# A change to a kernel

A Trainium2 kernel in raw Bass. Each change is traced through the code before it is run; then its result is given, and at the end why.

## The inputs

From the reference program:

~~~python
kernel_name = 'mk_xattn_ffn_d1_seqx_r8_f20e63'
_drawn_inputs = setup_inputs
def setup_inputs(seed: int=0):
    np.random.seed(seed)
    _w = jnp.asarray
    def _rec_inputs():
        import jax
        import jax.numpy as jnp
        _rk = jax.random.key(seed)
        x = -0.0002928 + 1 * jax.random.normal(jax.random.fold_in(_rk, 1), (16, 128, 256), jnp.float32)
        _lenS = 128 - jax.random.randint(jax.random.fold_in(_rk, 7), (16,), 0, max(1, 128 // 4) + 1, jnp.int32)
        _lenS2 = 128 - jax.random.randint(jax.random.fold_in(_rk, 8), (16,), 0, max(1, 128 // 4) + 1, jnp.int32)
        fside_S2_0 = -0.00337071 + 1.01897 * jax.random.normal(jax.random.fold_in(_rk, 11), (128,), jnp.float32)
        _ctx_2048P = jax.random.normal(jax.random.fold_in(_rk, 12), (16, 16, 256), jnp.float32)
        _ctx_2048c = jax.random.dirichlet(jax.random.fold_in(_rk, 512), 0.3 * jnp.ones((16,), jnp.float32), (16, 128))
        _ctx_2048t = jnp.einsum('bsk,bkd->bsd', _ctx_2048c, _ctx_2048P)
        _ctx_2048t = _ctx_2048t * jax.lax.rsqrt(jnp.mean(jnp.square(_ctx_2048t)) + 1e-12) * 0.953939
        ctx_2048 = 0.000675642 + 1.00031 * (_ctx_2048t + 0.3 * jax.random.normal(jax.random.fold_in(_rk, 612), (16, 128, 256), jnp.float32))
        return (x, fside_S2_0, ctx_2048)
    x, fside_S2_0, ctx_2048 = _rec_inputs()
    def _L0_xattn_setup():
        import jax, jax.numpy as jnp
        import numpy as np
        key = jax.random.key(seed)
        ks = jax.random.split(key, 5)
        B, D, L, NH = (2, 128, 256, 8)
        H = D // NH
        return {'v': jax.random.normal(ks[0], (B, D, L), jnp.float32), 'k': jax.random.normal(ks[1], (H, L), jnp.float32) * 0.1, 'bias': jax.random.normal(ks[2], (D,), jnp.float32), 'x1': jax.random.normal(ks[3], (B, D, L), jnp.float32), 'x2': jax.random.normal(ks[4], (B, D, L), jnp.float32), 'num_heads': NH}
    _L0_xattn_all = _L0_xattn_setup()
    _L0_xattn_in = {k: v for k, v in _L0_xattn_all.items() if k in ('k',)}
    del _L0_xattn_all
    def _L0_ffn_setup():
        import jax, jax.numpy as jnp
        import numpy as np
        E, TOPK, H, I = (8, 2, 256, 512)
        SOFTCAP = 30.0
        key = jax.random.key(seed)
        ks = jax.random.split(key, 5)
        s = 1.0 / np.sqrt(H)
        si = 1.0 / np.sqrt(I)
        return {'hidden_states': jax.random.normal(ks[0], (4, 256, H), jnp.float32), 'w_gate': jax.random.normal(ks[1], (H, E), jnp.float32) * s, 'w1': jax.random.normal(ks[2], (E, H, I), jnp.float32) * s, 'w3': jax.random.normal(ks[3], (E, H, I), jnp.float32) * s, 'w2': jax.random.normal(ks[4], (E, I, H), jnp.float32) * si}
    _L0_ffn_all = _L0_ffn_setup()
    _L0_ffn_in = {k: v for k, v in _L0_ffn_all.items() if k in ('w_gate', 'w1', 'w3', 'w2')}
    del _L0_ffn_all
    return {'x': x, 'fside_S2_0': fside_S2_0, 'ctx_2048': ctx_2048, 'L0_xattn_k': _L0_xattn_in['k'], 'L0_ffn_w_gate': _L0_ffn_in['w_gate'], 'L0_ffn_w1': _L0_ffn_in['w1'], 'L0_ffn_w3': _L0_ffn_in['w3'], 'L0_ffn_w2': _L0_ffn_in['w2']}
def setup_inputs(seed=0):
    import zlib
    import numpy as np
    out = dict(_drawn_inputs(seed))
    spreads = {}
    factors = {}
    for name, (base, spread) in spreads.items():
        noise = np.random.default_rng([zlib.crc32(name.encode()), seed]).standard_normal(out[name].shape)
        drawn = base * np.exp(spread * noise) if base else spread * noise
        out[name] = jnp.asarray(drawn.astype(out[name].dtype))
    for name, factor in factors.items():
        out[name] = (out[name] * factor).astype(out[name].dtype)
    return out
~~~

## The kernel

This version passes the check below. Parts that the changes do not touch are left out, as marked.

~~~python
from contextlib import ExitStack
import concourse.bass as bass
from concourse import mybir
P = 128
F32 = mybir.dt.float32
F32R = mybir.dt.float32r
I32 = mybir.dt.int32
ALU = mybir.AluOpType
ACT = mybir.ActivationFunctionType
AX = mybir.AxisListType
LN_EPS = 1e-5
SOFTCAP = 30.0
TOPK = 2
def xattn_ffn_kernel(nc, x, fside, ctx, k, w_gate, w1, w3, w2, out):
    B, D, L = x.shape
    H = k.shape[0]
    NH = D // H
    E = w_gate.shape[1]
    INNER = w1.shape[2]
    LB = L // P
    KB = INNER // P
    TOKENS = B * D
    CAP = TOKENS + P
    TILES = (TOPK * TOKENS + E * (P - 1)) // P
    SPARE = TILES - TOPK * TOKENS // P
    ROW = L + 2
    W_COL, ID_COL = L, L + 1
    CH = 512 // P
    NC = NH // CH
    assert B * NH == P and LB == 2 and NC == 2 and KB * P == 512 and H % 2 == 0
    kpad = nc.dram_tensor("kpad", (H, P + L), F32, kind="Internal").ap()
    regions = nc.dram_tensor("regions", (E * CAP + SPARE * P, ROW), F32, kind="Internal").ap()
    out_rows = out.rearrange("b d l -> (b d) l")
    def head_rows(t, h):
        return bass.AP(tensor=t.tensor, offset=h * (NH * L), ap=[[D * L, B], [L, NH], [1, L]])
    with ExitStack() as es:
        def sb(name, shape, dt=F32, scope=es):
            return scope.enter_context(nc.sbuf_tensor(name, shape, dt))
        def sem(name):
            return es.enter_context(nc.semaphore(name))
        def sems(name, n=2):
            return [sem(f"{name}{i}") for i in range(n)]
        ident = sb("ident", [P, P])
        ones = sb("ones", [P, P])
        earlier = sb("earlier", [P, P])
# ... lines 46 to 51 left out
        region = sb("region", [P, E])
# ... lines 53 to 67 left out
        flip = sb("flip", [P, P])
# ... lines 69 to 75 left out
        skip = sb("skip", [P, L])
        xn = sb("xn", [P, 2, L])
        st2 = sb("st2", [P, 2, 6])
        mv2 = sb("mv2", [P, 2, 2])
        ve2 = sb("ve2", [P, 2, 1])
# ... lines 81 to 86 left out
        tmax = sb("tmax", [P, 2])
        nbias = sb("nbias", [P, 2])
        ex = sb("ex", [P, 2, E])
        esum = sb("esum", [P, 2])
        rsum = sb("rsum", [P, 2])
        prob = sb("prob", [P, 2, E])
        best = sb("best", [P, 2, 8])
        best_at = sb("best_at", [P, 2, 8], mybir.dt.uint32)
# ... lines 95 to 99 left out
        pos = sb("pos", [P, 2, E])
        hpos = sb("hpos", [P, 2, TOPK, E])
        destf = sb("destf", [P, 2, TOPK])
        dest = sb("dest", [P, 4, TOPK], I32)
# ... lines 104 to 129 left out
            hank = sb("hank", [P, H, L], scope=mixing)
# ... lines 131 to 133 left out
            xr = sb("xr", [P, 4, L], scope=mixing)
            cr = sb("cr", [P, 4, L], scope=mixing)
            xhat = sb("xhat", [P, 2, L], scope=mixing)
            u = sb("u", [P, 2, L], scope=mixing)
            toep = sb("toep", [P, 2, L], scope=mixing)
            mixT = sb("mixT", [P, 2, LB, P], scope=mixing)
            base = sb("base", [P, 2, L], scope=mixing)
# ... lines 141 to 143 left out
        bank = [es.enter_context(nc.psum_tensor(f"bank{i}", [P, 512], F32)) for i in range(8)]
        conv_bank = [[bank[2 * m + c] for c in range(NC)] for m in range(LB)]
        vc_bank = bank[4]
        mix_bank = bank[5]
        skip_bank = bank[6]
# ... lines 149 to 163 left out
        s_diag = sem("s_diag")
        s_toepps = sem("s_toepps")
        s_toep = sem("s_toep")
        s_x, s_c = sems("s_x", 4), sems("s_c", 4)
        s_sum1, s_nm1, s_ssq1, s_ve1 = sem("s_sum1"), sem("s_nm1"), sem("s_ssq1"), sem("s_ve1")
        s_rstd1, s_nmr1, s_xhat = sem("s_rstd1"), sem("s_nmr1"), sem("s_xhat")
        s_st2 = sem("s_st2")
        s_u = sem("s_u")
        s_smat = sem("s_smat")
        s_vcps = sem("s_vcps")
        s_vcT = sem("s_vcT")
# ... lines 175 to 177 left out
        s_mixT = sem("s_mixT")
        s_mixps = sem("s_mixps")
        s_skps = sem("s_skps")
        s_skip, s_base = sem("s_skip"), sem("s_base")
        s_xn, s_mv2, s_rstd2, s_mv2a = sem("s_xn"), sem("s_mv2"), sem("s_rstd2"), sem("s_mv2a")
# ... lines 183 to 186 left out
        s_tmax, s_nb, s_ex = sem("s_tmax"), sem("s_nb"), sem("s_ex")
        s_rsum, s_prob = sem("s_rsum"), sem("s_prob")
        s_best, s_best_at, s_best_f = sem("s_best"), sem("s_best_at"), sem("s_best_f")
        s_hot, s_mask = sem("s_hot"), sem("s_mask")
        s_wt, s_msum_a, s_msum, s_rankps = sem("s_wt"), sem("s_msum_a"), sem("s_msum"), sem("s_rankps")
        s_pos, s_hpos, s_destf, s_dest = sem("s_pos"), sem("s_hpos"), sem("s_destf"), sem("s_dest")
# ... lines 193 to 209 left out
        TABLE_STEPS = 14
        def after(eng, s, n):
            if not (isinstance(n, int) and n <= 0):
                eng.wait_ge(s, n)
        def wait_apart(eng, *waits):
            for s, n in waits:
                eng.wait_ge(s, n)
            eng.sem_inc(s_apart[eng.engine], 1)
        def loads(eng, pair, n, q):
            after(eng, pair[q], (n - q) * 8 + 16)
        def scattered(eng, h, h4):
            if not (isinstance(h, int) and h < 0):
                eng.wait_ge(s_scat[h4], (h - h4) * 8 + 32)
        def steps(eng, step, lags, count, unroll=2):
            top = max(lags)
            lo = -(-max(top + 1, 2) // unroll) * unroll
            hi = lo + (count - lo) // unroll * unroll
            def live(t):
                return [0 <= t - g < count for g in lags]
            for t in range(lo):
                step(t, t % unroll, live(t))
            with eng.Fori(lo // unroll, hi // unroll) as i:
                for r in range(unroll):
                    step(i * unroll + r, r, [True] * len(lags))
            for t in range(hi, count + top):
                step(t, t % unroll, live(t))
        NORM, PREPARE, CONVOLVE, TO_ROWS, ROUTE, PLACE, SEND = range(7)
        def landed(eng, ring, h, h4):
            eng.wait_ge(ring[h4], (h - h4) * 4 + 16)
        def fill_behind(eng, part):
            eng.wait_ge(s_tab, 1)
            for e in range(part, E, 2):
                at = eng.value_load(fill_at[0:1, e:e + 1], min_val=e * CAP, max_val=e * CAP + TOKENS)
                eng.dma_start(regions[bass.ds(at, P), :], filler[:, :]).then_inc(s_fill[part], 16)
        CHUNKS = 2 * E
        def high_chunks(act, chunks):
            for n in chunks:
                act.activation(W13h[:, n // 2, n % 2], W13[:, n // 2, n % 2], ACT.Copy).then_inc(s_high, 1)
        def low_chunks(eng, chunks):
            for n in chunks:
                eng.wait_ge(s_high, n + 1)
                eng.tensor_tensor(W13l[:, n // 2, n % 2], W13[:, n // 2, n % 2], W13h[:, n // 2, n % 2].bitcast(F32),
                                  ALU.subtract).then_inc(s_low, 1)
        block = es.enter_context(nc.Block())
        @block.sync
        def _(sp):
            def load_x(h, q):
                after(sp, s_base, h - 3)
                after(sp, s_vcps, h - 3)
                sp.dma_start(xr[:, q, :], head_rows(x, h)).then_inc(s_x[q], 16)
                sp.dma_start(cr[:, q, :], head_rows(ctx, h)).then_inc(s_c[q], 16)
# ... lines 261 to 269 left out
            for n in range(4):
                sp.dma_start(hank[:, n * (H // 4):(n + 1) * (H // 4), :], bass.AP(
                    tensor=kpad.tensor, offset=n * (H // 4) * (P + L) + 1,
                    ap=[[1, P], [P + L, H // 4], [1, L]])).then_inc(s_diag, 16)
                if n == 0:
                    sp.wait_ge(s_diag, 16)
            def load_weights(e, part):
                if part == 0:
                    sp.dma_start(W13[:, bass.ds(e, 1), 0].rearrange("p e c n -> p (e c) n"), bass.AP(
                        tensor=w1.tensor, offset=e * (L * INNER),
                        ap=[[INNER, P], [P * INNER, LB], [1, INNER]])).then_inc(s_w, 16)
                else:
                    sp.dma_start(W13[:, bass.ds(e, 1), 1].rearrange("p e c n -> p (e c) n"), bass.AP(
                        tensor=w3.tensor, offset=e * (L * INNER),
                        ap=[[INNER, P], [P * INNER, LB], [1, INNER]])).then_inc(s_w, 16)
                    sp.dma_start(W2[:, bass.ds(e, 1)].rearrange("p e c n -> p (e c) n"), bass.AP(
                        tensor=w2.tensor, offset=e * (L * INNER),
                        ap=[[L, P], [P * L, KB], [1, L]])).then_inc(s_w, 16)
            def step(t, q, live):
                norm, to_rows = live
                if norm:
                    if not (isinstance(t, int) and t == 0):
                        load_x(t, q)
                    load_weights((t - q % 2) // 2, q % 2)
                if to_rows:
                    h, r = t - TO_ROWS, (q - TO_ROWS) % 2
                    sp.wait_ge(s_xn, h + 1)
                    sp.dma_start(head_rows(out, h), xn[:, r, :]).then_inc(s_xst[r], 16)
            steps(sp, step, [NORM, TO_ROWS], H, 4)
# ... lines 299 to 305 left out
            def tile(s, q, live):
                at = sp.value_load(tile_row[0:1, bass.ds(s, 1)], min_val=0, max_val=E * CAP + (SPARE - 1) * P)
                after(sp, s_meta, s - 1)
                after(sp, s_xTps, s - 1)
                sp.dma_start(xin[:, q, :], regions[bass.ds(at, P), :]).then_inc(s_xin[q], 16)
            steps(sp, tile, [0], TILES)
            for q in range(2):
                sp.wait_ge(s_add[q], (TILES + 1 - q) // 2 * 16)
        @block.gpsimd
        def _(pool):
# ... lines 316 to 342 left out
            LOW_AT = {H + 1: (0, 1), H + 2: (7,), H + 3: (8,), H + 5: (9, 10)}
            def step(t, q4, live):
# ... lines 345 to 347 left out
                def products(h, m):
                    pool.wait_ge(s_vcT, h + 1)
                    after(pool, s_conv, (h - 1) * LB * NC)
                    v = vcT[:, (q4 - PREPARE) % 4, 0, m, :].rearrange("p (b i) -> p i b", i=NH)
                    c = vcT[:, (q4 - PREPARE) % 4, 1, m, :].rearrange("p (b j) -> p b j", j=NH)
                    pool.tensor_tensor(kv[:, r, m],
                                       v.unsqueeze(3).to_broadcast([P, NH, B, NH]),
                                       c.unsqueeze(1).to_broadcast([P, NH, B, NH]),
                                       ALU.mult).then_inc(s_kv, 1)
                if prepare:
                    products(t - PREPARE, 0)
# ... lines 359 to 368 left out
                if send:
# ... lines 370 to 372 left out
                    pool.tensor_copy(rows[:, h4, :, ID_COL],
                                     out_row[:, bass.ds(h, 1)].to_broadcast([P, TOPK])).then_inc(s_id, 1)
                    wait_apart(pool, (s_id, h + 1), (s_dest, routed), (s_wt, routed), (s_rowB, h + 1))
                    for c in range(TOPK):
                        pool.indirect_dma_start(
# ... lines 378 to 385 left out
            def tile(s, q4, live):
                q = q4 % 2
                added = [] if isinstance(s, int) and s == 0 else [(s_add[1 - q], (s - 1 - (1 - q)) * 8 + 16)]
                wait_apart(pool, (s_ys, s + 1), (s_meta, s + 1), *added)
                pool.indirect_dma_start(
                    out=out_rows, out_offset=bass.IndirectOffsetOnAxis(ap=idx[q4][:, :], axis=0),
                    in_=ys[q][:, :], in_offset=None, bounds_check=TOKENS - 1, oob_is_err=False,
                    compute_op=ALU.add).then_inc(s_add[q], 16)
            steps(pool, tile, [0], TILES, 4)
        @block.scalar
        def _(act):
# ... lines 397 to 400 left out
            act.wait_ge(s_bias_ps, 1)
            act.activation(bias_pp[:, :], mix_bank[:, 0:H], ACT.Copy).then_inc(s_bias_pp, 1)
            act.wait_ge(s_bias_pp, 1)
            act.wait_ge(s_consts, 3)
            def step(t, q4, live):
# ... lines 406 to 408 left out
                if prepare:
                    h = t - PREPARE
                    act.wait_ge(s_vcps, h + 1)
                    after(act, s_z, (h - 3) * LB * NC)
                    act.activation(vcT[:, (q4 - PREPARE) % 4].rearrange("p a m t -> p (a m t)"), vc_bank[:, :], ACT.Copy).then_inc(s_vcT, 1)
                if gate:
                    h = t - ROUTE
                    act.wait_ge(s_xT2ps, h + 1)
                    after(act, s_logit, h - 1)
                    act.activation(xT2[:, q].rearrange("p m t -> p (m t)"), gate_bank[:, 0:L], ACT.Copy).then_inc(s_xT2, 1)
                    act.wait_ge(s_rowA, h + 1)
                    act.activation(rows[:, q4, 1, 0:L], rows[:, q4, 0, 0:L], ACT.Copy).then_inc(s_rowB, 1)
                if isinstance(t, int) and t == H + 3:
                    act.wait_ge(s_mixT, H * LB)
                    high_chunks(act, range(8, 9))
                if norm:
                    h = t
                    landed(act, s_x, h, q4)
                    act.activation(junk[:, :], xr[:, q4, :], ACT.Copy, accum_out=sum1[:, q, :]).then_inc(s_sum1, 1)
                    act.wait_ge(s_sum1, h + 1)
                    act.activation(nm1[:, q, :], sum1[:, q, :], ACT.Copy, scale=-1.0 / L).then_inc(s_nm1, 1)
                if gate:
                    h = t - ROUTE
                    act.wait_ge(s_logit, h + 1)
                    act.activation(th[:, q, :], gate_bank[:, L:L + E], ACT.Tanh, scale=1.0 / SOFTCAP).then_inc(s_th, 1)
                if isinstance(t, int) and t >= H:
                    if t == H:
                        act.wait_ge(s_w, 3 * E * 16)
                        act.wait_ge(s_toepps, H // 2)
                        high_chunks(act, range(0, 2))
                    if t == H + 1:
                        act.wait_ge(s_toepps, H)
                        high_chunks(act, range(2, 4))
                    if t == H + 2:
                        act.wait_ge(s_conv, H * LB * NC)
                        high_chunks(act, range(4, 8))
                if norm:
# ... lines 446 to 449 left out
                    act.wait_ge(s_ssq1, h + 1)
                    act.activation(ve1[:, q, :], ssq1[:, q, :], ACT.Copy, bias=LN_EPS, scale=1.0 / L).then_inc(s_ve1, 1)
                if prepare:
                    h = t - PREPARE
                    after(act, s_skps, h - 1)
                    act.activation(skip_mat[:, r, :], same_b[:, :, :].rearrange("p b j -> p (b j)"), ACT.Copy,
                                   scale=bias_pp[:, bass.ds(h, 1)]).then_inc(s_smat, 1)
                if gate and q == 1:
                    h = t - ROUTE
# ... lines 459 to 462 left out
                if norm:
                    h = t
                    act.wait_ge(s_rstd1, h + 1)
                    act.activation(nmr1[:, q, :], nm1[:, q, :], ACT.Copy, scale=rstd1[:, q, :]).then_inc(s_nmr1, 1)
                    act.wait_ge(s_nmr1, h + 1)
                    after(act, s_vcps, h - 1)
                    after(act, s_u, h - 1)
                    act.activation(xhat[:, q, :], xr[:, q4, :], ACT.Identity, bias=nmr1[:, q, :],
                                   scale=rstd1[:, q, :]).then_inc(s_xhat, 1)
                if to_rows:
                    h, h4 = t - TO_ROWS, (q4 - TO_ROWS) % 4
                    act.wait_ge(s_mv2, h + 1)
                    act.activation(nm2[:, r, :], mv2[:, r, 0:1], ACT.Copy, scale=-1.0).then_inc(s_nm2, 1)
                if to_rows:
                    h, h4 = t - TO_ROWS, (q4 - TO_ROWS) % 4
                    act.wait_ge(s_nm2, h + 1)
                    act.wait_ge(s_rstd2, h + 1)
                    act.activation(nmr2[:, r, :], nm2[:, r, :], ACT.Copy, scale=rstd2[:, r, :]).then_inc(s_nmr2, 1)
                    act.wait_ge(s_nmr2, h + 1)
                    act.wait_ge(s_xn, h + 1)
                    scattered(act, h - 4, h4)
                    act.activation(rows[:, h4, 0, 0:L], xn[:, r, :], ACT.Identity, bias=nmr2[:, r, :],
                                   scale=rstd2[:, r, :]).then_inc(s_rowA, 1)
                if prepare:
                    h = t - PREPARE
                    act.wait_ge(s_toepps, h + 1)
                    after(act, s_conv, (h - 1) * LB * NC)
                    act.activation(toep[:, r, :], skip_bank[:, L:2 * L], ACT.Copy).then_inc(s_toep, 1)
            steps(act, step, [NORM, PREPARE, TO_ROWS, ROUTE], H, 4)
            act.activation(silu0[:, :], neg_half[:, :], ACT.Silu)
            act.wait_ge(s_base, H)
            act.wait_ge(s_mixps, H)
            act.wait_ge(s_u, H)
            high_chunks(act, range(9, CHUNKS))
            fill_behind(act, 1)
            def tile(s, q4, live):
                q = q4 % 2
                now_x, now_h, now_y = live
                if now_x:
                    act.wait_ge(s_xTps, s + 1)
                    after(act, s_h3, s - 1)
                    after(act, s_xTl, s - 1)
                    act.activation(xTh[:, q].rearrange("p m t -> p (m t)"), xT_bank[:, 0:L], ACT.Copy).then_inc(s_xT, 1)
                if now_h:
                    n, r = s - 1, 1 - q
# ... lines 508 to 520 left out
        def _(dve):
            dve.memset(kin[:, 0:P], 0.0).then_inc(s_kzero, 1)
            dve.wait_ge(s_consts, 3)
            dve.tensor_copy(region[:, :], region_i[:, :]).then_inc(s_setup, 1)
            dve.tensor_copy(expert[:, :], expert_i[:, :]).then_inc(s_setup, 1)
            dve.tensor_copy(head_f[:, :], head_i[:, :]).then_inc(s_setup, 1)
# ... lines 527 to 533 left out
            dve.scalar_tensor_tensor(row0[:, :], pid_bf[:, :], float(D - NH), pid_f[:, :], ALU.mult,
                                     ALU.add).then_inc(s_setup, 1)
            dve.wait_ge(s_setup, 8)
            dve.tensor_scalar(out_row[:, :], head_f[:, :], row0[:, :], None, ALU.add).then_inc(s_setup, 1)
            def z_bank(h, h4, m, c):
                n = (m * NC + c)
                dve.wait_ge(s_conv, h * (LB * NC) + n + 1)
                cb = vcT[:, h4, 1, m, :].rearrange("p (b i) -> p i b", i=NH)[:, c * CH:(c + 1) * CH, :]
                dve.tensor_tensor(z[:, m, c * CH:(c + 1) * CH, :].rearrange("p i (b j) -> p i b j", b=B),
                                  conv_bank[m][c][:, :].rearrange("p (i b j) -> p i b j", i=CH, b=B),
                                  cb.unsqueeze(3).to_broadcast([P, CH, B, NH]), ALU.mult).then_inc(s_z, 1)
            def sum_i(h, q, m):
                dve.wait_ge(s_z, h * (LB * NC) + (m + 1) * NC)
                after(dve, s_mixps, h - 1)
                dve.tensor_reduce(mixT[:, q, m, :], z[:, m, :, :].rearrange("p i t -> p t i"), AX.X,
                                  ALU.add).then_inc(s_mixT, 1)
            LOW_AT = {H + 1: (2,), H + 2: range(3, 7)}
            def step(t, q4, live):
                prepare, convolve, to_rows, route, place = live
                q = q4 % 2
                r = 1 - q
                route = route and q == 1
                place = place and q == 0
                if to_rows:
                    z_bank(t - TO_ROWS, (q4 - TO_ROWS) % 4, 1, 1)
                if place:
                    h, a = t - PLACE, (q4 - PLACE) % 4 // 2
                    dve.wait_ge(s_mask, h + 1)
                    dve.tensor_tensor(msum_a[:, :], msum[:, a, :], mask[:, 0, :], ALU.add).then_inc(s_msum_a, 2)
                if to_rows:
                    sum_i(t - TO_ROWS, r, 1)
                if place:
                    h, a = t - PLACE, (q4 - PLACE) % 4 // 2
                    dve.wait_ge(s_msum_a, h + 1)
                    dve.tensor_tensor(msum[:, 1 - a, :], msum_a[:, :], mask[:, 1, :], ALU.add).then_inc(s_msum, 2)
                if prepare:
                    h, h4 = t - PREPARE, (q4 - PREPARE) % 4
                    dve.wait_ge(s_xhat, h + 1)
                    landed(dve, s_c, h, h4)
                    after(dve, s_skps, h - 1)
                    dve.tensor_tensor(u[:, r, :], xhat[:, r, :], cr[:, h4, :], ALU.mult).then_inc(s_u, 1)
                if convolve:
                    z_bank(t - CONVOLVE, (q4 - CONVOLVE) % 4, 0, 0)
                if place:
                    h = t - PLACE
                    dve.wait_ge(s_rankps, h + 1)
                    dve.tensor_tensor(pos[:, :, :], mix_bank[:, L:L + 2 * E].rearrange("p (a e) -> p a e", a=2),
                                      region[:, :].unsqueeze(1).to_broadcast([P, 2, E]), ALU.add).then_inc(s_pos, 2)
                if route:
                    h = t - ROUTE
                    dve.wait_ge(s_th, h + 1)
                    dve.tensor_reduce(tmax[:, :], th[:, :, :], AX.X, ALU.max).then_inc(s_tmax, 2)
                if to_rows:
                    h = t - TO_ROWS
                    dve.wait_ge(s_mixps, h + 1)
                    dve.wait_ge(s_base, h + 1)
                    after(dve, s_rowA, h - 1)
                    if not (isinstance(h, int) and h < 2):
                        loads(dve, s_xst, h - 2, r)
                    dve.tensor_tensor(xn[:, r, :], mix_bank[:, 0:L], base[:, r, :], ALU.add).then_inc(s_xn, 1)
                if place:
                    h = t - PLACE
                    dve.wait_ge(s_pos, h + 1)
                    dve.tensor_tensor(hpos[:, :, :, :], hot[:, :, :, :],
                                      pos[:, :, :].unsqueeze(2).to_broadcast([P, 2, TOPK, E]),
                                      ALU.mult).then_inc(s_hpos, 2)
                if route:
                    h = t - ROUTE
                    dve.wait_ge(s_tmax, h + 1)
                    dve.tensor_scalar(nbias[:, :], tmax[:, :], -SOFTCAP, None, ALU.mult).then_inc(s_nb, 2)
                if to_rows:
                    h = t - TO_ROWS
                    dve.wait_ge(s_xn, h + 1)
                    dve.bn_stats(st2[:, r, :], xn[:, r, :]).then_inc(s_st2, 1)
                if place:
                    h = t - PLACE
                    dve.wait_ge(s_hpos, h + 1)
                    dve.tensor_reduce(destf[:, :, :], hpos[:, :, :, :], AX.X, ALU.add).then_inc(s_destf, 2)
                if convolve:
                    z_bank(t - CONVOLVE, (q4 - CONVOLVE) % 4, 0, 1)
                if place:
                    h, h4 = t - PLACE, (q4 - PLACE) % 4
                    dve.wait_ge(s_destf, h + 1)
                    dve.tensor_copy(dest[:, h4 - 1:h4 + 1, :], destf[:, :, :]).then_inc(s_dest, 2)
                if route:
                    h = t - ROUTE
                    dve.wait_ge(s_ex, h + 1)
                    dve.reciprocal(rsum[:, :], esum[:, :]).then_inc(s_rsum, 2)
                if to_rows:
                    h = t - TO_ROWS
                    wait_apart(dve, (s_st2, h + 1))
                    dve.bn_aggr(mv2[:, r, :], st2[:, r, :]).then_inc(s_mv2, 1)
                if route:
                    h = t - ROUTE
                    dve.wait_ge(s_rsum, h + 1)
                    dve.tensor_tensor(prob[:, :, :], ex[:, :, :], rsum[:, :].unsqueeze(2).to_broadcast([P, 2, E]),
                                      ALU.mult).then_inc(s_prob, 2)
                if to_rows:
                    h = t - TO_ROWS
                    dve.wait_ge(s_mv2, h + 1)
                    dve.tensor_scalar(ve2[:, r, :], mv2[:, r, 1:2], LN_EPS, None, ALU.add).then_inc(s_mv2a, 1)
                if isinstance(t, int):
                    low_chunks(dve, LOW_AT.get(t, ()))
                if convolve:
                    h, h4 = t - CONVOLVE, (q4 - CONVOLVE) % 4
                    landed(dve, s_x, h, h4)
                    dve.wait_ge(s_skps, h + 1)
                    dve.wait_ge(s_toep, h + 1)
                    dve.tensor_tensor(skip[:, :], skip_bank[:, 0:L], cr[:, h4, :], ALU.mult).then_inc(s_skip, 1)
                if route:
                    h = t - ROUTE
                    wait_apart(dve, (s_prob, h + 1))
                    for a in range(2):
                        dve.max(best[:, a, :], prob[:, a, :]).then_inc(s_best, 1)
                if convolve:
                    h, h4 = t - CONVOLVE, (q4 - CONVOLVE) % 4
                    dve.wait_ge(s_skip, h + 1)
                    dve.tensor_tensor(base[:, q, :], skip[:, :], xr[:, h4, :], ALU.add).then_inc(s_base, 1)
                if route:
                    h = t - ROUTE
                    wait_apart(dve, (s_best, h + 1))
                    for a in range(2):
                        dve.max_index(best_at[:, a, :], best[:, a, :], prob[:, a, :]).then_inc(s_best_at, 1)
                if convolve:
                    sum_i(t - CONVOLVE, q, 0)
                if route:
                    h = t - ROUTE
                    dve.wait_ge(s_best_at, h + 1)
                    dve.tensor_copy(best_f[:, :, :], best_at[:, :, 0:TOPK]).then_inc(s_best_f, 2)
                if route:
                    h = t - ROUTE
                    dve.wait_ge(s_best_f, h + 1)
                    dve.tensor_tensor(hot[:, :, :, :], best_f[:, :, :].unsqueeze(3).to_broadcast([P, 2, TOPK, E]),
                                      expert[:, :].unsqueeze(1).unsqueeze(1).to_broadcast([P, 2, TOPK, E]),
                                      ALU.is_equal).then_inc(s_hot, 2)
                    dve.tensor_copy(rows[:, q4 - 1:q4 + 1, :, W_COL], best[:, :, 0:TOPK]).then_inc(s_wt, 2)
                if convolve:
                    z_bank(t - CONVOLVE, (q4 - CONVOLVE) % 4, 1, 0)
                if route:
                    h = t - ROUTE
                    dve.wait_ge(s_hot, h + 1)
                    after(dve, s_rankps, h - 1)
                    dve.tensor_tensor(mask[:, :, :], hot[:, :, 0, :], hot[:, :, 1, :], ALU.add).then_inc(s_mask, 2)
            steps(dve, step, [PREPARE, CONVOLVE, TO_ROWS, ROUTE, PLACE], H, 4)
            chain = [0]
            def link(ins):
                ins.then_inc(s_tab, 1)
                chain[0] += 1
                dve.wait_ge(s_tab, chain[0])
            dve.wait_ge(s_cnt, 1)
            cnt = skip_bank[0:1, 0:E]
            link(dve.tensor_tensor(fill_at[:, :], cnt, region[0:1, :], ALU.add))
            link(dve.tensor_scalar(nt_i[:, :], cnt, float(P - 1), None, ALU.add))
            link(dve.tensor_scalar(nt_s[:, :], nt_i[:, :], P.bit_length() - 1, None, ALU.logical_shift_right))
            link(dve.tensor_copy(nt[:, :], nt_s[:, :]))
            link(dve.tensor_tensor_scan(upto[:, :], one_row[:, :], nt[:, :], 0.0, ALU.mult, ALU.add))
            link(dve.tensor_tensor(past[:, :, :], tile_f[:, :].unsqueeze(2).to_broadcast([1, TILES, E]),
                                   upto[:, :].unsqueeze(1).to_broadcast([1, TILES, E]), ALU.is_ge))
            link(dve.tensor_tensor(past_nt[:, :, :], past[:, :, :],
                                   nt[:, :].unsqueeze(1).to_broadcast([1, TILES, E]), ALU.mult))
            link(dve.tensor_reduce(eid[:, :], past[:, :, :], AX.X, ALU.add))
            link(dve.tensor_reduce(first[:, :], past_nt[:, :, :], AX.X, ALU.add))
            link(dve.tensor_scalar(tile_expert[:, :], eid[:, :], float(E - 1), None, ALU.min))
            link(dve.tensor_tensor(inside[:, :], tile_f[:, :], first[:, :], ALU.subtract))
# ... lines 698 to 702 left out
            def tile(s, q4, live):
# ... lines 704 to 722 left out
                if now_h:
# ... lines 724 to 726 left out
                    after(dve, s_gTps, n - 1)
                    dve.tensor_tensor(gated[:, r, :], act1[:, r, :], h3_bank[r][:, :], ALU.mult).then_inc(s_gated, 1)
            steps(dve, tile, [0, 1, 2], TILES, 4)
        @block.tensor
        def _(pe):
            pe.wait_ge(s_consts, 3)
            pe.wait_ge(s_bias, 16)
            pe.transpose(mix_bank[:, 0:H], bias_rows[:, :, :].rearrange("h b i -> h (b i)"),
                         ident[0:H, 0:H]).then_inc(s_bias_ps, 1)
            pe.wait_ge(s_wg, 16)
            pe.wait_ge(s_bias_pp, 1)
            def conv(h, q, m, c):
                after(pe, s_z, (h - 1) * (LB * NC) + m * NC + c + 1)
                for n in range(m + 1):
                    mm = pe.matmul(conv_bank[m][c][:, :],
                                   toep[:, q, (m - n) * P:(m - n + 1) * P],
                                   kv[:, q, n, c * CH:(c + 1) * CH].rearrange("p i b j -> p (i b j)"),
                                   start=(n == 0), stop=(n == m))
                mm.then_inc(s_conv, 1)
            def step(t, q4, live):
                prepare, convolve, to_rows, gate, place = live
                q = q4 % 2
                r = 1 - q
                place = place and q == 0
                if prepare:
                    h, h4 = t - PREPARE, (q4 - PREPARE) % 4
                    pe.wait_ge(s_xhat, h + 1)
                    landed(pe, s_c, h, h4)
                    after(pe, s_vcT, h)
                    for a, src in ((0, xhat[:, r, :]), (1, cr[:, h4, :])):
                        for m in range(LB):
                            mm = pe.transpose(vc_bank[:, (a * LB + m) * P:(a * LB + m + 1) * P],
                                              src[:, m * P:(m + 1) * P], ident[:, :])
                    mm.then_inc(s_vcps, 1)
                if gate:
                    h, h4 = t - ROUTE, (q4 - ROUTE) % 4
                    pe.wait_ge(s_rowA, h + 1)
                    after(pe, s_th, h)
                    for m in range(LB):
                        mm = pe.transpose(gate_bank[:, m * P:(m + 1) * P], rows[:, h4, 0, m * P:(m + 1) * P], ident[:, :])
                    mm.then_inc(s_xT2ps, 1)
                if convolve:
                    h = t - CONVOLVE
                    pe.wait_ge(s_kv, (h + 1) * LB)
                    pe.wait_ge(s_toep, h + 1)
                    conv(h, q, 0, 0)
                if gate:
                    h = t - ROUTE
                    pe.wait_ge(s_xT2, h + 1)
                    for m in range(LB):
                        mm = pe.matmul(gate_bank[:, L:L + E], xT2[:, q, m, :], wg[:, m, :],
                                       start=(m == 0), stop=(m == LB - 1))
                    mm.then_inc(s_logit, 1)
                if place:
                    h, a = t - PLACE, (q4 - PLACE) % 4 // 2
                    pe.wait_ge(s_mask, h + 1)
                    after(pe, s_msum, h - 1)
                    pe.wait_ge(s_xn, h + 2 if gate else h + 1)
                    both = mix_bank[:, L:L + 2 * E].rearrange("p (a e) -> p a e", a=2)
                    pe.matmul(both, earlier[:, :], mask[:, :, :], start=True, stop=False)
                    pe.matmul(both, ones[:, :], msum[:, a, :].unsqueeze(1).to_broadcast([P, 2, E]), start=False, stop=False)
                    pe.matmul(mix_bank[:, L + E:L + 2 * E], ones[:, :], mask[:, 0, :], start=False,
                              stop=True).then_inc(s_rankps, 2)
                if convolve:
                    conv(t - CONVOLVE, q, 0, 1)
                if to_rows:
                    h = t - TO_ROWS
                    pe.wait_ge(s_mixT, (h + 1) * LB)
                    after(pe, s_xn, h)
                    after(pe, s_pos, h - 1 - q)
                    for m in range(LB):
                        mm = pe.transpose(mix_bank[:, m * P:(m + 1) * P], mixT[:, r, m, :], ident[:, :])
                    mm.then_inc(s_mixps, 1)
                if convolve:
                    conv(t - CONVOLVE, q, 1, 0)
                    conv(t - CONVOLVE, q, 1, 1)
                if prepare:
                    h = t - PREPARE
                    pe.wait_ge(s_u, h + 1)
                    after(pe, s_skip, h)
                    pe.wait_ge(s_smat, h + 1)
                    pe.matmul(skip_bank[:, 0:L], skip_mat[:, r, :], u[:, r, :], start=True, stop=True).then_inc(s_skps, 1)
                    after(pe, s_toep, h)
                    if isinstance(h, int) and h < 4:
                        pe.wait_ge(s_diag, 16 if h == 0 else 4 * 16)
                    pe.matmul(skip_bank[:, L:2 * L], flip[:, :], hank[:, bass.ds(h, 1), :].rearrange("p a l -> p (a l)"),
                              start=True, stop=True).then_inc(s_toepps, 1)
            steps(pe, step, [PREPARE, CONVOLVE, TO_ROWS, ROUTE, PLACE], H, 4)
            pe.wait_ge(s_msum, H)
            pe.wait_ge(s_pos, H)
            pe.matmul(skip_bank[:, 0:E], ones[:, :], msum[:, H // 2 % 2, :], start=True, stop=True).then_inc(s_cnt, 1)
            pe.wait_ge(s_w, 3 * E * 16)
            pe.wait_ge(s_low, CHUNKS)
            pe.wait_ge(s_tab, TABLE_STEPS)
            pe.wait_ge(s_z, H * LB * NC)
            def products(out, r, e, which):
                for m in range(LB):
                    high = W13h[:, bass.ds(e, 1), which, m, :]
                    low = W13l[:, bass.ds(e, 1), which, m, :]
                    for x_part, w_part in ((xTh, high), (xTh, low), (xTl, high)):
                        mm = pe.matmul(out, x_part[:, r, m, :], w_part,
                                       start=(m == 0 and w_part is high and x_part is xTh),
                                       stop=(m == LB - 1 and x_part is xTl))
                return mm
            def tile(s, q4, live):
                q = q4 % 2
                now_x, now_h, now_y = live
                if now_x:
                    loads(pe, s_xin, s, q)
                    after(pe, s_xTl, s)
                    for m in range(LB):
                        mm = pe.transpose(xT_bank[:, m * P:(m + 1) * P], xin[:, q, m * P:(m + 1) * P], ident[:, :])
                    mm.then_inc(s_xTps, 1)
                if now_h:
                    n, r = s - 1, 1 - q
# ... lines 842 to 846 left out
                if now_y:
# ... lines 848 to 850 left out
                    for m in range(KB):
                        mm = pe.transpose(gT_bank[:, m * P:(m + 1) * P], gated[:, q, m * P:(m + 1) * P], ident[:, :])
                    mm.then_inc(s_gTps, 1)
                if now_h:
                    n, r = s - 1, 1 - q
                    after(pe, s_gated, n - 1)
                    products(h3_bank[r][:, :], r, e, 1).then_inc(s_h3, 1)
                if now_y:
# ... lines 859 to 862 left out
                    for m in range(KB):
                        mm = pe.matmul(y_bank[q][:, 0:L], gT[:, q, m, :],
                                       W2[:, bass.ds(e, 1), m, :], start=(m == 0), stop=(m == KB - 1))
                    mm.then_inc(s_y, 1)
            steps(pe, tile, [0, 1, 2], TILES, 4)
_INS = ['x', 'fside_S2_0', 'ctx_2048', 'L0_xattn_k', 'L0_ffn_w_gate', 'L0_ffn_w1', 'L0_ffn_w3', 'L0_ffn_w2']
_OUTS = [((16, 128, 256), 'float32')]
def kernel(**inputs):
# ... lines 871 to 876 left out
    for name in _INS:
        a = _np.ascontiguousarray(inputs[name])
        arrays[f"in_{name}_dram"] = a
        args.append(nc.dram_tensor(f"in_{name}_dram", a.shape, _mybir.dt.from_np(a.dtype), kind="ExternalInput").ap())
    for i, (shape, dtype) in enumerate(_OUTS):
        dt = _mybir.dt.from_np(_np.dtype(dtype))
        args.append(nc.dram_tensor(f"out_{i}_dram", shape, dt, kind="ExternalOutput").ap())
# ... lines 884 to 888 left out
~~~

## The check

Each version is built for the chip and then run in the instruction-level simulator with its race detector on. The run must end, and the outputs must be finite and agree with the reference within bounds. A version can fail by a data race, a semaphore race, a deadlock, NaN or inf, wrong values, a read of memory that it has not written, or a refusal by the build. The simulator fills memory that was never written with NaN and refuses most reads of bytes that still belong to an earlier tile.

## Change 1, to the kernel above

~~~diff
--- before.py
+++ after.py
@@ -574,11 +574,6 @@
                     dve.tensor_tensor(u[:, r, :], xhat[:, r, :], cr[:, h4, :], ALU.mult).then_inc(s_u, 1)
                 if convolve:
                     z_bank(t - CONVOLVE, (q4 - CONVOLVE) % 4, 0, 0)
-                if place:
-                    h = t - PLACE
-                    dve.wait_ge(s_rankps, h + 1)
-                    dve.tensor_tensor(pos[:, :, :], mix_bank[:, L:L + 2 * E].rearrange("p (a e) -> p a e", a=2),
-                                      region[:, :].unsqueeze(1).to_broadcast([P, 2, E]), ALU.add).then_inc(s_pos, 2)
                 if route:
                     h = t - ROUTE
                     dve.wait_ge(s_th, h + 1)
@@ -591,6 +586,62 @@
                     if not (isinstance(h, int) and h < 2):
                         loads(dve, s_xst, h - 2, r)
                     dve.tensor_tensor(xn[:, r, :], mix_bank[:, 0:L], base[:, r, :], ALU.add).then_inc(s_xn, 1)
+                if route:
+                    h = t - ROUTE
+                    dve.wait_ge(s_tmax, h + 1)
+                    dve.tensor_scalar(nbias[:, :], tmax[:, :], -SOFTCAP, None, ALU.mult).then_inc(s_nb, 2)
+                if to_rows:
+                    h = t - TO_ROWS
+                    dve.wait_ge(s_xn, h + 1)
+                    dve.bn_stats(st2[:, r, :], xn[:, r, :]).then_inc(s_st2, 1)
+                if convolve:
+                    z_bank(t - CONVOLVE, (q4 - CONVOLVE) % 4, 0, 1)
+                if route:
+                    h = t - ROUTE
+                    dve.wait_ge(s_ex, h + 1)
+                    dve.reciprocal(rsum[:, :], esum[:, :]).then_inc(s_rsum, 2)
+                if to_rows:
+                    h = t - TO_ROWS
+                    wait_apart(dve, (s_st2, h + 1))
+                    dve.bn_aggr(mv2[:, r, :], st2[:, r, :]).then_inc(s_mv2, 1)
+                if route:
+                    h = t - ROUTE
+                    dve.wait_ge(s_rsum, h + 1)
+                    dve.tensor_tensor(prob[:, :, :], ex[:, :, :], rsum[:, :].unsqueeze(2).to_broadcast([P, 2, E]),
+                                      ALU.mult).then_inc(s_prob, 2)
+                if to_rows:
+                    h = t - TO_ROWS
+                    dve.wait_ge(s_mv2, h + 1)
+                    dve.tensor_scalar(ve2[:, r, :], mv2[:, r, 1:2], LN_EPS, None, ALU.add).then_inc(s_mv2a, 1)
+                if isinstance(t, int):
+                    low_chunks(dve, LOW_AT.get(t, ()))
+                if convolve:
+                    h, h4 = t - CONVOLVE, (q4 - CONVOLVE) % 4
+                    landed(dve, s_x, h, h4)
+                    dve.wait_ge(s_skps, h + 1)
+                    dve.wait_ge(s_toep, h + 1)
+                    dve.tensor_tensor(skip[:, :], skip_bank[:, 0:L], cr[:, h4, :], ALU.mult).then_inc(s_skip, 1)
+                if route:
+                    h = t - ROUTE
+                    wait_apart(dve, (s_prob, h + 1))
+                    for a in range(2):
+                        dve.max(best[:, a, :], prob[:, a, :]).then_inc(s_best, 1)
+                if convolve:
+                    h, h4 = t - CONVOLVE, (q4 - CONVOLVE) % 4
+                    dve.wait_ge(s_skip, h + 1)
+                    dve.tensor_tensor(base[:, q, :], skip[:, :], xr[:, h4, :], ALU.add).then_inc(s_base, 1)
+                if place:
+                    h = t - PLACE
+                    dve.wait_ge(s_rankps, h + 1)
+                    dve.tensor_tensor(pos[:, :, :], mix_bank[:, L:L + 2 * E].rearrange("p (a e) -> p a e", a=2),
+                                      region[:, :].unsqueeze(1).to_broadcast([P, 2, E]), ALU.add).then_inc(s_pos, 2)
+                if route:
+                    h = t - ROUTE
+                    wait_apart(dve, (s_best, h + 1))
+                    for a in range(2):
+                        dve.max_index(best_at[:, a, :], best[:, a, :], prob[:, a, :]).then_inc(s_best_at, 1)
+                if convolve:
+                    sum_i(t - CONVOLVE, q, 0)
                 if place:
                     h = t - PLACE
                     dve.wait_ge(s_pos, h + 1)
@@ -599,65 +650,6 @@
                                       ALU.mult).then_inc(s_hpos, 2)
                 if route:
                     h = t - ROUTE
-                    dve.wait_ge(s_tmax, h + 1)
-                    dve.tensor_scalar(nbias[:, :], tmax[:, :], -SOFTCAP, None, ALU.mult).then_inc(s_nb, 2)
-                if to_rows:
-                    h = t - TO_ROWS
-                    dve.wait_ge(s_xn, h + 1)
-                    dve.bn_stats(st2[:, r, :], xn[:, r, :]).then_inc(s_st2, 1)
-                if place:
-                    h = t - PLACE
-                    dve.wait_ge(s_hpos, h + 1)
-                    dve.tensor_reduce(destf[:, :, :], hpos[:, :, :, :], AX.X, ALU.add).then_inc(s_destf, 2)
-                if convolve:
-                    z_bank(t - CONVOLVE, (q4 - CONVOLVE) % 4, 0, 1)
-                if place:
-                    h, h4 = t - PLACE, (q4 - PLACE) % 4
-                    dve.wait_ge(s_destf, h + 1)
-                    dve.tensor_copy(dest[:, h4 - 1:h4 + 1, :], destf[:, :, :]).then_inc(s_dest, 2)
-                if route:
-                    h = t - ROUTE
-                    dve.wait_ge(s_ex, h + 1)
-                    dve.reciprocal(rsum[:, :], esum[:, :]).then_inc(s_rsum, 2)
-                if to_rows:
-                    h = t - TO_ROWS
-                    wait_apart(dve, (s_st2, h + 1))
-                    dve.bn_aggr(mv2[:, r, :], st2[:, r, :]).then_inc(s_mv2, 1)
-                if route:
-                    h = t - ROUTE
-                    dve.wait_ge(s_rsum, h + 1)
-                    dve.tensor_tensor(prob[:, :, :], ex[:, :, :], rsum[:, :].unsqueeze(2).to_broadcast([P, 2, E]),
-                                      ALU.mult).then_inc(s_prob, 2)
-                if to_rows:
-                    h = t - TO_ROWS
-                    dve.wait_ge(s_mv2, h + 1)
-                    dve.tensor_scalar(ve2[:, r, :], mv2[:, r, 1:2], LN_EPS, None, ALU.add).then_inc(s_mv2a, 1)
-                if isinstance(t, int):
-                    low_chunks(dve, LOW_AT.get(t, ()))
-                if convolve:
-                    h, h4 = t - CONVOLVE, (q4 - CONVOLVE) % 4
-                    landed(dve, s_x, h, h4)
-                    dve.wait_ge(s_skps, h + 1)
-                    dve.wait_ge(s_toep, h + 1)
-                    dve.tensor_tensor(skip[:, :], skip_bank[:, 0:L], cr[:, h4, :], ALU.mult).then_inc(s_skip, 1)
-                if route:
-                    h = t - ROUTE
-                    wait_apart(dve, (s_prob, h + 1))
-                    for a in range(2):
-                        dve.max(best[:, a, :], prob[:, a, :]).then_inc(s_best, 1)
-                if convolve:
-                    h, h4 = t - CONVOLVE, (q4 - CONVOLVE) % 4
-                    dve.wait_ge(s_skip, h + 1)
-                    dve.tensor_tensor(base[:, q, :], skip[:, :], xr[:, h4, :], ALU.add).then_inc(s_base, 1)
-                if route:
-                    h = t - ROUTE
-                    wait_apart(dve, (s_best, h + 1))
-                    for a in range(2):
-                        dve.max_index(best_at[:, a, :], best[:, a, :], prob[:, a, :]).then_inc(s_best_at, 1)
-                if convolve:
-                    sum_i(t - CONVOLVE, q, 0)
-                if route:
-                    h = t - ROUTE
                     dve.wait_ge(s_best_at, h + 1)
                     dve.tensor_copy(best_f[:, :, :], best_at[:, :, 0:TOPK]).then_inc(s_best_f, 2)
                 if route:
@@ -669,6 +661,14 @@
                     dve.tensor_copy(rows[:, q4 - 1:q4 + 1, :, W_COL], best[:, :, 0:TOPK]).then_inc(s_wt, 2)
                 if convolve:
                     z_bank(t - CONVOLVE, (q4 - CONVOLVE) % 4, 1, 0)
+                if place:
+                    h = t - PLACE
+                    dve.wait_ge(s_hpos, h + 1)
+                    dve.tensor_reduce(destf[:, :, :], hpos[:, :, :, :], AX.X, ALU.add).then_inc(s_destf, 2)
+                if place:
+                    h, h4 = t - PLACE, (q4 - PLACE) % 4
+                    dve.wait_ge(s_destf, h + 1)
+                    dve.tensor_copy(dest[:, h4 - 1:h4 + 1, :], destf[:, :, :]).then_inc(s_dest, 2)
                 if route:
                     h = t - ROUTE
                     dve.wait_ge(s_hot, h + 1)
@@ -777,40 +777,42 @@
                         mm = pe.matmul(gate_bank[:, L:L + E], xT2[:, q, m, :], wg[:, m, :],
                                        start=(m == 0), stop=(m == LB - 1))
                     mm.then_inc(s_logit, 1)
+                if convolve:
+                    conv(t - CONVOLVE, q, 0, 1)
+                if to_rows:
+                    h = t - TO_ROWS
+                    pe.wait_ge(s_mixT, (h + 1) * LB)
+                    after(pe, s_xn, h)
+                    after(pe, s_pos, h - 2 + q)
+                    for m in range(LB):
+                        mm = pe.transpose(mix_bank[:, m * P:(m + 1) * P], mixT[:, r, m, :], ident[:, :])
+                    mm.then_inc(s_mixps, 1)
+                if convolve:
+                    conv(t - CONVOLVE, q, 1, 0)
                 if place:
                     h, a = t - PLACE, (q4 - PLACE) % 4 // 2
                     pe.wait_ge(s_mask, h + 1)
                     after(pe, s_msum, h - 1)
-                    pe.wait_ge(s_xn, h + 2 if gate else h + 1)
+                    pe.wait_ge(s_xn, h + 1 + to_rows + gate)
                     both = mix_bank[:, L:L + 2 * E].rearrange("p (a e) -> p a e", a=2)
                     pe.matmul(both, earlier[:, :], mask[:, :, :], start=True, stop=False)
                     pe.matmul(both, ones[:, :], msum[:, a, :].unsqueeze(1).to_broadcast([P, 2, E]), start=False, stop=False)
                     pe.matmul(mix_bank[:, L + E:L + 2 * E], ones[:, :], mask[:, 0, :], start=False,
                               stop=True).then_inc(s_rankps, 2)
                 if convolve:
-                    conv(t - CONVOLVE, q, 0, 1)
-                if to_rows:
-                    h = t - TO_ROWS
-                    pe.wait_ge(s_mixT, (h + 1) * LB)
-                    after(pe, s_xn, h)
-                    after(pe, s_pos, h - 1 - q)
-                    for m in range(LB):
-                        mm = pe.transpose(mix_bank[:, m * P:(m + 1) * P], mixT[:, r, m, :], ident[:, :])
-                    mm.then_inc(s_mixps, 1)
-                if convolve:
-                    conv(t - CONVOLVE, q, 1, 0)
                     conv(t - CONVOLVE, q, 1, 1)
                 if prepare:
                     h = t - PREPARE
+                    after(pe, s_toep, h)
+                    after(pe, s_skip, h)
+                    if isinstance(h, int) and h < 4:
+                        pe.wait_ge(s_diag, 16 if h == 0 else 4 * 16)
+                    pe.matmul(skip_bank[:, L:2 * L], flip[:, :], hank[:, bass.ds(h, 1), :].rearrange("p a l -> p (a l)"),
+                              start=True, stop=True).then_inc(s_toepps, 1)
                     pe.wait_ge(s_u, h + 1)
                     after(pe, s_skip, h)
                     pe.wait_ge(s_smat, h + 1)
                     pe.matmul(skip_bank[:, 0:L], skip_mat[:, r, :], u[:, r, :], start=True, stop=True).then_inc(s_skps, 1)
-                    after(pe, s_toep, h)
-                    if isinstance(h, int) and h < 4:
-                        pe.wait_ge(s_diag, 16 if h == 0 else 4 * 16)
-                    pe.matmul(skip_bank[:, L:2 * L], flip[:, :], hank[:, bass.ds(h, 1), :].rearrange("p a l -> p (a l)"),
-                              start=True, stop=True).then_inc(s_toepps, 1)
             steps(pe, step, [PREPARE, CONVOLVE, TO_ROWS, ROUTE, PLACE], H, 4)
             pe.wait_ge(s_msum, H)
             pe.wait_ge(s_pos, H)
~~~

### Trace

1. The hunks, in order.
 - DVE: `pos` (reads `mix_bank[:, L:L+2E]`, increments `s_pos`) moves from before `xn` to after `base`.
 - DVE: `hpos` moves to after `sum_i(..., 0)`; `destf` and `dest` move to after `z_bank(1, 0)`. The other DVE blocks keep their relative order.
 - PE: the `place` matmuls (`mix_bank`, `s_rankps`) move from before conv(0,1) to after conv(1,0), behind the `mixT` transposes.
 - PE: the transposes' wait changes from `h - 1 - q` to `h - 2 + q` on `s_pos`. The place wait becomes `s_xn >= h + 1 + to_rows + gate`.
 - PE: the flip matmul (`skip_bank[:, L:2L]`, `s_toepps`) now precedes the skip matmul (`skip_bank[:, 0:L]`, `s_skps`), with an added `after(pe, s_skip, h)`.

2. Constants: H = 16, PREPARE 1, CONVOLVE 2, TO_ROWS 3, ROUTE 4, PLACE 5. Place runs only for even t, with h = 1 at t=6 up to h = 15 at t=20. Each pos adds 2, so `s_pos` is 2 after t=6, 4 after t=8 and 16 after t=20. That matches `pe.wait_ge(s_pos, H)`.

3. Is `s_xn >= h + 1 + to_rows + gate` right? At t=6, place h=1 gives 4. The xn of step 6 has h=3 and raises `s_xn` to 4. At t=18, h=13 gives 16, which is reached. At t=20 both flags are false and h=15 gives 16. The place matmuls therefore follow the xn read of the same bank, and this closes.

4. Does the moved DVE chain keep its data? `hpos` waits `s_pos`, and it precedes the step's `hot` write. In an even step route is off, so `hot` is not rewritten there. `destf` and `dest` keep their waits. `mask` is written in odd steps behind `after(dve, s_rankps, h - 1)`. At t=7, h=3 needs 2, which step 6 supplies. This closes.

5. Can the transposes' `s_pos` wait be met? At t=4, h=1 and q=0 give -1, which is skipped. At t=5, h=2 and q=1 give 1. The first `s_pos` increment comes from DVE step 6, after `wait_ge(s_rankps, 2)`. PE supplies that in its own step 6, behind the blocked t=5 transposes. The old formula gave 0 there. The printed increments already account for the final 16, so no other source is implied. PE stops at t=5 for ever. Even if t=5 passed, t=6 asks for 1 and t=7 for 3, while step 6 leaves only 2. This is a certain deadlock.

6. Does anything fail before t=5? The reordered `skip_bank` pair first runs at t=1, h=0. PE waits `s_diag` 16, issues flip into columns 256..511 and increments `s_toepps` to 1. It then needs `s_u` >= 1 and `s_smat` >= 1, and writes columns 0..255. Meanwhile ACT runs `act.wait_ge(s_toepps, h + 1)` and reads `skip_bank[:, L:2 * L]`. [P, 512] in F32 is exactly one 2 KiB bank.

7. Is the ACT read ordered with the skip matmul? PE waits `s_toep >= h` = 0 before flip, and nothing asks for `s_toep >= 1` before the skip matmul. `s_skip >= h` is also 0. In the other direction, ACT's printed `s_skps` wait is only `h - 1`, in the smat block. Could `s_u` or `s_smat` order them? `s_u` comes from xhat and cr, and `s_smat` is issued on ACT before the toep copy, so neither carries the copy's completion. The left-out ACT lines in the norm and gate parts cannot be checked. DVE does not close it either: its wait on `s_toep` guards only its own read of the bank.

8. Did the old order have this gap? It issued skip, then flip, and only then signalled `s_toepps`. The next skip waited `s_skip >= h`, whose DVE instruction had waited for `s_toep`. The old guard held and the swap removed it. The Trainium skill's PSUM page says that two engines on one bank and quadrant collide even at disjoint columns, so the separate column halves do not help. After the diag DMA releases flip, u and smat are likely already done, so the matmul and the ACT copy overlap almost at once.

9. Is the new flip itself guarded against DVE's skip read of the previous head? `after(pe, s_skip, h)` closes that, and `after(pe, s_toep, h)` closes the old ACT read.

10. Ranking: the `skip_bank` conflict between the PE write and the ACT read arises at t=1, with no ordering edge on any schedule. The `s_pos` deadlock is certain but is reached only at t=5. A detector that reports at the access meets the bank conflict first; one that reports only at the end would show the hang. The forecast is the bank race, with deadlock as the close alternative.

Verdict before the run: it fails with a data race (chance of passing: 2 in 100).

### Result

The version failed with a data race.

~~~text
PsumBankConflict: PSUM bank conflict (core 0): Activation READ(bank6) and the earlier PE WRITE(bank6) both use PSUM bank 6, partitions 0-31, and nothing orders them: the earlier instruction is PE instruction #7 and engine Activation is only synchronized with PE instructions through #6.
Prior Instruction I-2634 :  PE Matmult wait:S[s_smat]>=1 out=[dt.float32@bank6_set:[[512, 128], [1, 256]]] in=[dt.float32@u_set:[[512, 128], [1, 256]], dt.float32@skip_mat_set:[[256, 128], [1, 128]]] start_tensor_calc=True stop_tensor_calc=True tile_size=(128, 128) tile_position=(0, 0)  update:S[s_skps]++1
Current Instruction I-912 : ACT Activation wait:S[s_toepps]>=1 out=[dt.float32@toep_set:[[512, 128], [1, 256]]] in=[dt.float32@bank6_set+256:[[512, 128], [1, 256]], 0, 1, 0] func=ActivationFunctionType.Copy  update:S[s_toep]++1
~~~

## Trying a fix

Steps 7 and 8 found it: the ACT copy in I-912 knows PE through #6, while #7, the skip matmul I-2634, writes the same bank 6. That matmul must wait `s_toep >= h + 1`. Step 5's transposes also need the preceding place's count: `h - 3 + q`.

~~~diff
--- before.py
+++ after.py
@@ -784,5 +784,5 @@
                     pe.wait_ge(s_mixT, (h + 1) * LB)
                     after(pe, s_xn, h)
-                    after(pe, s_pos, h - 2 + q)
+                    after(pe, s_pos, h - 3 + q)
                     for m in range(LB):
                         mm = pe.transpose(mix_bank[:, m * P:(m + 1) * P], mixT[:, r, m, :], ident[:, :])
@@ -811,5 +811,5 @@
                               start=True, stop=True).then_inc(s_toepps, 1)
                     pe.wait_ge(s_u, h + 1)
-                    after(pe, s_skip, h)
+                    pe.wait_ge(s_toep, h + 1)
                     pe.wait_ge(s_smat, h + 1)
                     pe.matmul(skip_bank[:, 0:L], skip_mat[:, r, :], u[:, r, :], start=True, stop=True).then_inc(s_skps, 1)
~~~

Flip, ACT copy, skip matmul and DVE read now follow one another on bank 6; the removed `s_skip` wait still stands before flip. For `s_pos`, t=5 asks 0, t=7 and t=8 ask 2, t=9 asks 4, each supplied by an earlier place step. The new risk is a cycle, since PE now waits for the end of ACT's step; no printed wait closes one, but left-out Pool and ACT lines could. Chance of passing: 88 in 100.

The patched version passed the check.

The run confirms that the two edits together pass the check; it was not run on a chip, and neither edit was tested alone. The `s_toep` wait cures the bank fault. It gives up the overlap of the skip matmul with ACT's toep copy. Putting the skip matmul back before flip would also order it, but would take back that part of the change.

## Why change 1 failed

The rule is the PSUM page's, and the checker applies it here: two engines may not use one bank and quadrant at once, even at disjoint columns. The old order raised `s_toepps` after both matmuls, and the next skip was held by `s_skip`, behind DVE's `s_toep` wait.

A run on a chip could go wrong: the page reports a collision error and wrong data for colliding readers.

The trace in hindsight. The forecast was right. Steps 6 and 7 decided it. The message settles the doubt in step 7 about left-out ACT lines: no wait there orders PE #7 before I-912. Step 8's "likely already done" was a guess about timing that the verdict did not need.

The deadlock of step 5 recounts correctly: t=5 asks `s_pos` for 2 - 2 + 1 = 1, and the first increment comes at t=6. No run showed it by itself. The patched version removes it with `h - 3 + q`, which gives 0 at t=5, 0 at t=6 and 2 at t=7.

To carry over. When two matmuls that share a PSUM bank and quadrant are reordered, check which of them raises the semaphore that another engine's access there waits on, and whether the other is still ordered with that access, even at disjoint columns.
